# A change to a kernel

A Trainium2 kernel in raw Bass. Each change is traced through the code before it is run; then its result is given, and at the end why.

## The kernel

This version passes the check below. Parts that the changes do not touch are left out, as marked.

~~~python
from contextlib import ExitStack
import concourse.bass as bass
from concourse import mybir
P = 128
F32 = mybir.dt.float32
F32R = mybir.dt.float32r
U32 = mybir.dt.uint32
I32 = mybir.dt.int32
ALU = mybir.AluOpType
ACT = mybir.ActivationFunctionType
AX = mybir.AxisListType
LN_EPS = 1e-5
SCAN_EPS = 1e-12
class Progress:
    def __init__(self, sem, events):
        self.sem, self.events, self.told = sem, events, 0
    def at(self, event, b):
        return self.sem, b * len(self.events) + (self.events.index(event) + 1)
    def done(self, event):
        assert self.events[self.told % len(self.events)] == event, (event, self.events[self.told % len(self.events)])
        self.told += 1
        return self.sem, 1
class Runs:
    def __init__(self, sem, events):
        self.sem, self.events, self.told = sem, events, 0
        self.flat = [(r, e) for r, names in enumerate(events) for e in names]
    def at(self, event, r):
        return self.sem, self.flat.index((r, event)) + 1
    def done(self, event, r):
        assert self.flat[self.told] == (r, event), (self.flat[self.told], r, event)
        self.told += 1
        return self.sem, 1
# ... lines 33 to 37 left out
    def at(self, event, b):
        return self.of(event).at(event, b)
    def done(self, event):
        return self.of(event).done(event)
def moe_hybrid_kernel(nc, x, wqkT, wvT, b_qk, b_v, woT, b_o, W_x, W_dt, b_dt, A_logT, D_skip, W_out, b_out2,
                      gate_w, w1, w2, out):
    NSEQ, L, D = x.shape
    T = L // P
    H = 16
    DH = D // H
    E, _, FF = w1.shape
    FC = FF // P
    R = W_dt.shape[0]
    N = A_logT.shape[0] // D
    SCALE = float(DH) ** -0.5
    assert D == P and T == 2 and FC == 4 and E == 8 and N == 16
# ... lines 54 to 57 left out
    group_of = {ly: [(g, q) for g, n in enumerate(sizes) for q in range(n)] for ly, sizes in GROUPS.items()}
# ... lines 59 to 62 left out
    def blocks_of(ly, g):
        return (slots_of(ly, g) * P - E) // P + E
    def late(b):
        return b >= LATE
# ... lines 67 to 70 left out
    NBS = [blocks_of(*run) for run in RUNS]
    FIRST = [sum(NBS[:r]) for r in range(len(RUNS))]
    NSLOTS = [slots_of(*run) for run in RUNS]
    NB = max(NBS)
    STORES = [-(-n // 4) for n in NBS]
    SEGS = sorted(set(NSLOTS))
    RING = 6
    ZEROS = 2 * -(-NB // (4 * RING))
    CHUNK = [sum(STORES[:r]) for r in range(len(RUNS))]
    EARLY = [RUNS.index(run) for run in ((2, 1), (2, 3), (2, 4))]
# ... lines 81 to 90 stand in the diff
    with ctx:
        def sb(name, shape, dt=F32):
            return ctx.enter_context(nc.sbuf_tensor(name, shape, dt))
        def bank(name):
            return ctx.enter_context(nc.psum_tensor(name, [P, 512], F32))
        def sem(name):
            return ctx.enter_context(nc.semaphore(name))
        ident = sb("ident", [P, P])
        upto = sb("upto", [P, P])
        seg = {n: sb(f"seg{n}", [P, E, n]) for n in SEGS}
        thr = sb("thr", [P, E])
# ... lines 102 to 107 stand in the diff
        ln_eps = sb("ln_eps", [P, 1])
        scan_eps = sb("scan_eps", [P, 1])
        wqk_s = sb("wqk_s", [P, HG, 2, P])
        wv_s = sb("wv_s", [P, P])
        bqk_s = sb("bqk_s", [P, HG, 2])
        bqk_m = sb("bqk_m", [P, HG, 2])
# ... lines 114 to 116 left out
        wx_s = sb("wx_s", [P, R + 2 * N])
        wdt_s = sb("wdt_s", [R, P])
        bdt_s = sb("bdt_s", [P, P])
        Abc = sb("Abc", [P, N * D])
        D_s = sb("D_s", [P, P])
        wout_s = sb("wout_s", [P, P])
        bout_s = sb("bout_s", [P, P])
        gate_s = sb("gate_s", [P, E])
# ... lines 125 to 142 left out
        u_s = sb("u_s", [P, T, P])
        uT = sb("uT", [P, L])
        yTs = sb("yTs", [P, L])
        dlrT = sb("dlrT", [R, L])
        bc_b = sb("bc_b", [P, 2, T, 2 * N])
        dneg = sb("dneg", [P, T, P])
        delta = sb("delta", [P, T, P])
        du_b = sb("du_b", [P, 2, T, P])
        Rs_b = sb("Rs_b", [P, 2, T, P])
# ... lines 152 to 158 stand in the diff
        p_mv = sb("p_mv", [P, T, 2])
        p_lv = sb("p_lv", [P, T])
        p_rs = sb("p_rs", [P, T])
        xnT = {1: sb("p_xnT", [P, L]), 2: sb("q_xnT", [P, L])}
        q_st = sb("q_st", [P, T, 6])
        q_mv = sb("q_mv", [P, T, 2])
        q_lv = sb("q_lv", [P, T])
        q_rs = sb("q_rs", [P, T])
        xnb, top, topi, eb, gbuf, pos, tw = ({} for _ in range(7))
        for ly in (1, 2):
# ... lines 169 to 171 left out
            eb[ly] = sb(f"eb{ly}", [P, len(GROUPS[ly]), NB], I32)
# ... lines 173 to 179 left out
        hot_b = sb("hot", [P, E * GTM * K])
        inc_b = sb("inc", [P, E * GTM * K])
        rk_b = sb("rk", [P, E * GTM * K])
        gt = sb("gt", [P, E, E])
        nb = sb("nb", [P, E])
        iend = sb("iend", [P, E])
        ist = sb("ist", [P, E])
        posf = sb("posf", [P, GTM * K])
        le = sb("le", [P, NB, E])
        cnt = sb("cnt", [P, NB])
# ... lines 190 to 194 left out
        wcat = nc.dram_tensor("wcat", [E, P, 2 * FF], F32).ap()
        xg = [nc.dram_tensor(f"xg{n}", [NB * P, P], F32).ap() for n in range(2)]
# ... lines 197 to 199 left out
        sc = [bank(f"sc_bank{n}") for n in range(4)]
        late_bank = [sc[0][:, 0:512], sc[1][:, 0:512]]
        ma = bank("mix_bank")
# ... lines 203 to 206 left out
        c_pool, c_dve, c_act = sem("const_pool"), sem("const_dve"), sem("const_act")
# ... lines 208 to 218 left out
        def round_of(half, later=0):
# ... lines 220 to 232 left out
        attn_dve = Parts(Progress(sem("attn_ln_dve"), ["st0", "stats0", "stats1", "xn0", "xn"]),
                         Progress(sem("attn_qk_dve"), [f"qk{g}" for g in range(HG)]),
                         Progress(sem("attn_v_dve"), ["v"]),
                         Progress(sem("attn_max_dve"), [f"max{r}" for r in rounds]),
                         Progress(sem("attn_sum_dve"), ["rz", "attsum", "o"]),
                         Progress(sem("attn_out_dve"), ["x1"]))
        attn_act = Parts(Progress(sem("attn_ln_act"), ["ln", "rstd"]),
                         Progress(sem("attn_qk_act"), ["xnT"] + [f"qk{g}" for g in range(HG)]),
                         Progress(sem("attn_exp_act"), [f"exp{r}" for r in rounds]),
                         Progress(sem("attn_out_act"), ["oT"]))
        attn_pe = Parts(Progress(sem("attn_qk_pe"), ["xnT"] + [f"qk{g}" for g in range(HG)]),
                        Progress(sem("attn_v_pe"), ["v"]),
                        Progress(sem("attn_score_pe"), [f"score{r}" for r in rounds]),
                        Progress(sem("attn_out_pe"), ["oT", "out"]))
# ... lines 247 to 253 stand in the diff
                         Progress(sem("scan_exp_act"), ["E0"] + [e for k in chunks for e in [f"L{k}"] + ([f"E{k + 1}"] if k + 1 < CHUNKS else [])
                                                                 + [f"r{k}"]]),
                         Progress(sem("scan_yT_act"), ["yT"]))
        scan_pe = Parts(Progress(sem("scan_pe"), ["uT", "xdbl", "dpre", "R"]),
                        Progress(sem("scan_sum_pe"), [f"S{k}" for k in chunks]),
                        Progress(sem("scan_out_pe"), ["yT", "out"]))
        late_pe = Progress(sem("late_pe"), [f"Y{k}" for k in chunks] + ["out"])
# ... lines 261 to 267 stand in the diff
            prep_dve[ly] = Parts(Progress(sem(f"prep{ly}_dve"), ["st0", "stats0", "stats1", "xn0", "xn"]),
                                 Progress(sem(f"prep{ly}_top_dve"), ["top0", "top1", "topi"]))
            prep_act[ly] = Parts(Progress(sem(f"prep{ly}_act"), ["ln", "rstd"]), Progress(sem(f"prep{ly}_xnT_act"), ["xnT"]))
            prep_pe[ly] = Progress(sem(f"prep{ly}_pe"), ["xnT", "lg"])
            route_dve[ly] = Progress(sem(f"route{ly}_dve"), ROUTE)
            route_act[ly] = Progress(sem(f"route{ly}_act"), ["texp"])
            route_pe[ly] = Progress(sem(f"route{ly}_pe"), ["cnt"])
            comb_dve[ly] = Progress(sem(f"comb{ly}_dve"), ["k0", "x"])
# ... lines 276 to 299 left out
        head, tail_a, front, middle, tail_s = ({} for _ in range(5))
# ... lines 301 to 307 left out
        def final_at(n, half, later=0):
            return [b for p, h, bs in FINAL for b in bs if (n - p) * HALVES + half - h == later]
        def prepared(n):
            early = tail_s.get(n - 1)
            return [(b, 0) for b in [early] if b is not None and not late(b)] + [(b, 2) for b in [tail_s.get(n)] if b is not None and late(b)]
        def routed(n):
            return [(ly, group_of[ly][b][0]) for ly, b in [(1, tail_a.get(n))] + [(2, b) for b, _ in prepared(n)]
# ... lines 315 to 317 left out
        def run_events(n, half):
            events = []
            for r, run in enumerate(RUNS):
# ... lines 321 to 334 left out
        def wait_latest(eng, *uses):
            for progress, event, b in uses:
                if has(b):
                    eng.wait_ge(*progress.at(event, b))
                    return
# ... lines 340 to 347 left out
        def qk_bank(b, g):
            return ma if alone(b) else (ma, mp)[g % 2]
        def by_expert(t, ly, g):
            return t[:, 0:E * slots_of(ly, g)].rearrange("p (e j) -> p e j", e=E)
        def exp_slot(k):
            return rings[:, k % SLOTS]
# ... lines 354 to 360 stand in the diff
            def load_block_weights(r, b):
                ly = RUNS[r][0]
                n = FIRST[r] + b
                if n >= WR:
                    before, at = block_at(n - WR)
                    sp.wait_ge(*run_pe.at(f"dn{at}", before))
                e = sp.value_load(eb[ly][0:1, RUNS[r][1], b:b + 1], min_val=0, max_val=E - 1)
# ... lines 368 to 392 left out
            for e in range(E):
# ... lines 394 to 396 left out
            sp.wait_ge(c_pool, CONSTS)
            for o in range(0, NB, 4 * RING):
                n = min(4 * RING, NB - o)
                for v in xg_v:
                    sp.dma_start(v[:, o:o + n], stage[:, 0:n]).then_inc(s_zero, 16)
            sp.wait_ge(w_cat, 16 * 2 * E)
# ... lines 403 to 430 left out
            sp.wait_ge(s_out, 16 * NSEQ)
        W_ATTN = 16 * 6
        W_SCAN = 16 * 7
        @block.gpsimd
        def _(pool):
            for dst, src in ((wx_s, W_x), (wdt_s, W_dt), (wout_s, W_out)):
                pool.dma_start(dst[:], src).then_inc(w_scan, 16)
            for dst, src in ((bdt_s, b_dt), (Abc, A_logT), (D_s, D_skip), (bout_s, b_out2)):
                pool.dma_start(dst[:], src.partition_broadcast(P)).then_inc(w_scan, 16)
            pool.memset(ident[:], 0.0).then_inc(c_pool, 1)
# ... lines 441 to 446 stand in the diff
            for b in range(NB):
                pool.memset(iotab[:, b:b + 1], float(b)).then_inc(c_pool, 1)
            for n in SEGS:
                pool.memset(seg[n][:, :, 0:1], 0.0).then_inc(c_pool, 1)
                pool.memset(seg[n][:, :, 1:], 1.0).then_inc(c_pool, 1)
# ... lines 452 to 464 stand in the diff
                pool.wait_ge(s_xin[b], 16)
                pool.wait_ge(*attn_dve.at("xn", b))
                pool.tensor_tensor(X[:, b], X[:, b], bo_s[:].unsqueeze(1).broadcast_to([P, T, P]),
                                   ALU.add).then_inc(*attn_pool.done("xb"))
            def scan_exponents(b, k):
                c, s, _ = quarter(k)
                Rs = Rs_b[:, b % 2]
                if k == 0:
                    pool.wait_ge(*scan_act.at("R", b))
                if k < SLOTS:
                    wait_latest(pool, (scan_dve, f"P{k + SLOTS}", b - 1))
                else:
                    pool.wait_ge(*scan_dve.at(f"P{k - SLOTS}", b))
# ... lines 478 to 515 stand in the diff
                    pool.wait_ge(*route_dve[ly].at("pos", g))
                    if r >= 2:
                        for j in range(max(STORES[r - 2] - RING, 0), STORES[r - 2]):
                            pool.wait_ge(*stage_loaded(r - 2, j))
                    else:
                        pool.wait_ge(s_zero, 16 * ZEROS)
                pool.indirect_dma_start(xg[r % 2], bass.IndirectOffsetOnAxis(ap=pos[ly][:, g, n:n + 1], axis=0),
# ... lines 523 to 534 left out
            def phase(n):
                a, c, cm, ct, cn = (m.get(p) for m, p in ((head, n), (front, n), (middle, n), (tail_s, n), (front, n + 1)))
                if n == 0:
                    pool.wait_ge(c_act, 1)
                    pool.tensor_scalar(Abc[:], Abc[:], -1.0, None, ALU.mult).then_inc(c_pool, 1)
                    pool.wait_ge(c_pool, CONSTS + 1)
                for half in range(HALVES):
                    if half == 0 and a is not None:
                        attn_residual(a)
                    if half % 2 == 0 and half >= 2 and cm is not None:
                        pool.wait_ge(*scan_dve.at(f"P{half // 2 - 1}", cm))
                    if half % 2 == 0 and half // 2 + 1 < CHUNKS and cm is not None:
                        scan_exponents(cm, half // 2 + 1)
                    if half == 14 and c is not None:
# ... lines 549 to 564 stand in the diff
                        spread = HALVES if cm is not None else 1
                        for m in range(half * total // spread, min((half + 1) * total // spread, total)):
                            scatter_rows(ly, g, m)
                    if cn is not None and half in GATHER_HALVES:
                        gather_rows(1, cn, half - GATHER_HALVES[0])
                    for m in range(T * K):
# ... lines 571 to 574 left out
        def _(act):
            act.preload_act_table_set("natural_log_exp_and_others")
            act.wait_ge(c_pool, CONSTS)
# ... lines 578 to 582 left out
            def attn_xnT(b):
                act.wait_ge(*attn_pe.at("xnT", b))
                act.activation(a_xnT[:], ma[:, 0:L], ACT.Copy).then_inc(*attn_act.done("xnT"))
# ... lines 586 to 594 left out
            def attn_exp(b, r):
                act.wait_ge(*attn_dve.at(f"max{r}", b))
                s = sc[round_bank(b, r)]
# ... lines 598 to 604 left out
            def scan_uT(b):
                act.wait_ge(*scan_pe.at("uT", b))
                act.activation(uT[:], ma[:, 0:L], ACT.Copy).then_inc(*scan_act.done("uT"))
            def scan_xdbl(b):
                act.wait_ge(*scan_pe.at("xdbl", b))
                act.activation(dlrT[:], ma[0:R, 0:L], ACT.Copy).then_inc(*scan_act.done("dlr"))
                wait_latest(act, (scan_dve, f"X{CHUNKS - 1}", b - 2))
                act.activation(bc_b[:, b % 2], ma[:, L:L + T * 2 * N].rearrange("p (c n) -> p c n", c=T),
                               ACT.Copy).then_inc(*scan_act.done("bc"))
            def scan_softplus(b):
                act.wait_ge(*scan_dve.at("dneg", b))
                act.activation(dneg[:], dneg[:], ACT.Exp).then_inc(*scan_act.done("exp"))
                act.wait_ge(*scan_act.at("exp", b))
                act.activation(dneg[:], dneg[:], ACT.Ln, bias=ones[:, 0:1]).then_inc(*scan_act.done("log"))
            def scan_R(b):
                act.wait_ge(*scan_pe.at("R", b))
                wait_latest(act, (scan_pool, f"arg{CHUNKS - 1}", b - 2))
                act.activation(Rs_b[:, b % 2], ma[:, 0:T * P].rearrange("p (c d) -> p c d", c=T),
                               ACT.Copy).then_inc(*scan_act.done("R"))
            def scan_E(b, k):
                act.wait_ge(*scan_pool.at(f"arg{k}", b))
                act.activation(exp_slot(k), exp_slot(k), ACT.Exp).then_inc(*scan_act.done(f"E{k}"))
            def scan_L(b, k):
                act.wait_ge(*scan_act.at(f"E{k}", b))
# ... lines 629 to 635 stand in the diff
                act.activation(rec_slot(k), rec_slot(k), ACT.Exp, scale=-1.0).then_inc(*scan_act.done(f"r{k}"))
            def scan_yT(b):
                act.wait_ge(*scan_pe.at("yT", b))
                act.activation(yTs[:], ma[:, 0:L], ACT.Copy).then_inc(*scan_act.done("yT"))
            def late_yT(b):
                act.wait_ge(*late_pe.at("Y7", b - LATE))
                act.activation(yTs[:], late_bank[b % 2][:, 0:L], ACT.Copy).then_inc(*late_act.done("yT"))
# ... lines 643 to 659 left out
            def phase(n):
                a, at, c, cm, ct = (m.get(n) for m in (head, tail_a, front, middle, tail_s))
                for half in range(HALVES):
# ... lines 663 to 668 left out
                    if half == 2 and c is not None:
                        rstd(scan_act, scan_dve, c, s_mv, s_lv, s_rs)
# ... lines 671 to 679 left out
                    if half == 5 and ct is not None and late(ct):
                        late_yT(ct)
                    if half == 8 and ct is not None and late(ct):
# ... lines 683 to 693 left out
                    if half == 12 and ct is not None and not late(ct):
                        scan_yT(ct)
                    if half == 14 and ct is not None and not late(ct):
# ... lines 697 to 700 left out
                    if half % 2 == 0 and cm is not None:
                        scan_L(cm, half // 2)
                    if half % 2 == 1 and half < 15 and cm is not None:
                        scan_E(cm, half // 2 + 1)
                    if half % 2 == 1 and cm is not None:
                        scan_r(cm, half // 2)
# ... lines 707 to 720 left out
        def _(dve):
            dve.wait_ge(c_pool, CONSTS)
            dve.tensor_reduce(copy_rows[:], ident[:].rearrange("p (j r d) -> p r j d", j=HG, d=DH), AX.XY,
                              ALU.add).then_inc(c_dve, 1)
            dve.wait_ge(w_attn, W_ATTN)
            dve.tensor_scalar(wqk_s[:, :, 0, :], wqk_s[:, :, 0, :], SCALE, None, ALU.mult).then_inc(c_dve, 1)
            dve.tensor_scalar(bqk_s[:, :, 0], bqk_s[:, :, 0], SCALE, None, ALU.mult).then_inc(c_dve, 1)
            dve.wait_ge(c_dve, 3)
            for n in range(2):
                r = LOW_COPY[n]
                dve.tensor_scalar(bqk_m[:, :, n], bqk_s[:, :, n], copy_rows[:, r:r + 1], None, ALU.mult).then_inc(c_dve, 1)
# ... lines 732 to 739 left out
            def normalise(progress, act_progress, b, mv, rs, dst, events):
                dve.wait_ge(*act_progress.at("rstd", b))
                for c in range(T):
                    dve.tensor_scalar(dst[:, c, :], X[:, b, c, :], mv[:, c, 0:1], rs[:, c:c + 1], ALU.subtract,
                                      ALU.mult).then_inc(*progress.done(events[c]))
# ... lines 745 to 749 left out
            def attn_qk(b, g):
                dve.wait_ge(*attn_act.at(f"qk{g}", b))
                for n in range(2):
                    last = dve.scalar_tensor_tensor(out=qk[:, g, n, :], in0=qk_bank(b, g)[:, n * L:(n + 1) * L],
                                                    scalar=bqk_s[:, g, n:n + 1], in1=qk[:, g, n, :].bitcast(F32), op0=ALU.add,
                                                    op1=ALU.subtract)
                last.then_inc(*attn_dve.done(f"qk{g}"))
            def attn_v(b):
                dve.wait_ge(*attn_pe.at("v", b))
                dve.tensor_tensor(v_b[:, b % 2], mp[:, 0:T * P].rearrange("p (c d) -> p c d", c=T),
                                  bv_s[:].unsqueeze(1).broadcast_to([P, T, P]), ALU.add).then_inc(*attn_dve.done("v"))
            def attn_max(b, r):
                dve.wait_ge(*attn_pe.at(f"score{r}", b))
                dve.tensor_reduce(nmx_b[:, b % 2, :, r], sc[round_bank(b, r)][:].rearrange("p (c m) -> p c m", c=T), AX.X, ALU.max,
                                  negate=True).then_inc(*attn_dve.done(f"max{r}"))
            def attn_out(b):
# ... lines 766 to 768 left out
                dve.tensor_tensor(attsum[:], Z_b[:, b % 2], rz[:], ALU.mult).then_inc(*attn_dve.done("attsum"))
                dve.wait_ge(*attn_dve.at("attsum", b))
                v = v_b[:, b % 2].rearrange("p c (h d) -> p (c h) d", d=DH)
                dve.tensor_tensor(v, v,
                                  attsum[:].rearrange("p c h -> p (c h)").unsqueeze(2).broadcast_to([P, T * H, DH]),
                                  ALU.mult).then_inc(*attn_dve.done("o"))
            def attn_add(b):
                dve.wait_ge(*attn_pe.at("out", b))
                dve.wait_ge(*attn_pool.at("xb", b))
                dve.tensor_tensor(X[:, b], mp[:, 0:T * P].rearrange("p (c d) -> p c d", c=T), X[:, b],
                                  ALU.add).then_inc(*attn_dve.done("x1"))
            def scan_stats(b):
                dve.wait_ge(*comb_dve[1].at("x", b))
                stats(scan_dve, b, s_st, s_mv)
            def scan_norm(b):
                normalise(scan_dve, scan_act, b, s_mv, s_rs, u_s, ("u0", "u"))
            def scan_dpre(b):
                dve.wait_ge(*scan_pe.at("dpre", b))
                dve.tensor_tensor(delta[:], ma[:, 0:T * P].rearrange("p (c d) -> p c d", c=T),
                                  bdt_s[:].unsqueeze(1).broadcast_to([P, T, P]), ALU.add).then_inc(*scan_dve.done("dpre"))
                dve.wait_ge(*scan_dve.at("dpre", b))
                dve.scalar_tensor_tensor(out=dneg[:], in0=delta[:], scalar=-1.0, in1=delta[:], op0=ALU.mult,
                                         op1=ALU.min).then_inc(*scan_dve.done("dneg"))
            def scan_delta(b):
                dve.wait_ge(*scan_act.at("log", b))
                dve.scalar_tensor_tensor(out=delta[:], in0=delta[:], scalar=0.0, in1=dneg[:], op0=ALU.max,
# ... lines 795 to 803 stand in the diff
                    dve.wait_ge(*scan_dve.at("du", b))
                    wait_latest(dve, (scan_pe, f"S{CHUNKS - 1}", b - 1))
# ... lines 806 to 812 stand in the diff
                dve.wait_ge(*scan_pe.at(f"S{k}", b))
                dve.wait_ge(*scan_act.at(f"r{k}", b))
                for n in states:
                    s = slice((n % 4) * D, (n % 4 + 1) * D)
                    last = dve.scalar_tensor_tensor(out=rec_slot(k)[:, s], in0=sc[2 + k % 2][:, s], scalar=bc[:, c, N + n:N + n + 1],
                                                    in1=rec_slot(k)[:, s], op0=ALU.mult, op1=ALU.mult)
                last.then_inc(*scan_dve.done(f"X{k}"))
            def scan_add(b):
                dve.wait_ge(*(late_pe.at("out", b - LATE) if late(b) else scan_pe.at("out", b)))
                dve.wait_ge(*scan_pool.at("xb", b))
                o = late_bank[b % 2][:, L:L + T * P] if late(b) else ma[:, 0:T * P]
                dve.tensor_tensor(X[:, b], o.rearrange("p (c d) -> p c d", c=T), X[:, b],
                                  ALU.add).then_inc(*scan_dve.done("x3"))
            def prep_stats(ly, b):
                dve.wait_ge(*(attn_dve.at("x1", b) if ly == 1 else scan_dve.at("x3", b)))
# ... lines 828 to 833 left out
            def prep_top(ly, b):
# ... lines 835 to 837 left out
                for c in range(T):
                    dve.max(top[ly][:, q * T + c, :], mp[:, L + c * E:L + (c + 1) * E]).then_inc(*pr.done(f"top{c}"))
                dve.wait_ge(*pr.at("top1", b))
                dve.memset(tick[:, 2:3], 0.0)
                for c in range(T):
                    last = dve.max_index(topi[ly][:, q * T + c, :], top[ly][:, q * T + c, :], mp[:, L + c * E:L + (c + 1) * E])
                last.then_inc(*pr.done("topi"))
            def route_hot(ly, g):
# ... lines 846 to 848 left out
                dve.tensor_tensor(tdiff[:, 0:n], top[ly][:, 0:n, 0:K], top[ly][:, 0:n, 0:1].broadcast_to([P, n, K]),
                                  ALU.subtract).then_inc(*ro.done("diff"))
                dve.tensor_tensor(by_expert(hot_b, ly, g).rearrange("p e (c k) -> p e c k", k=K),
                                  topi[ly][:, 0:n, 0:K].unsqueeze(1).broadcast_to([P, E, n, K]),
                                  iota8[:].unsqueeze(2).unsqueeze(3).broadcast_to([P, E, n, K]), ALU.is_equal).then_inc(*ro.done("hot"))
            def route_weights(ly, g):
# ... lines 855 to 857 left out
                dve.tensor_reduce(tsum[:, 0:n], texp[:, 0:n], AX.X, ALU.add).then_inc(*ro.done("sum"))
# ... lines 859 to 861 left out
                dve.tensor_tensor(tw[ly][:, g, 0:n], texp[:, 0:n], trec[:, 0:n].unsqueeze(2).broadcast_to([P, n, K]),
                                  ALU.mult).then_inc(*ro.done("w"))
            def route_slots(ly, g):
                ro = route_dve[ly]
                w = slots_of(ly, g)
                n = E * w
                pre, tot = (mp[:, o:o + n].rearrange("p (e j) -> p e j", e=E) for o in (0, n))
                inc, rk = by_expert(inc_b, ly, g), by_expert(rk_b, ly, g)
                dve.wait_ge(*route_pe[ly].at("cnt", g))
                dve.tensor_tensor_scan(inc_b[:, 0:n], seg[w][:].rearrange("p e j -> p (e j)"), mp[:, n:2 * n],
                                       0.0, ALU.mult, ALU.add).then_inc(*ro.done("inc"))
                dve.wait_ge(*ro.at("inc", g))
                dve.tensor_tensor(gt[:], inc[:, :, w - 1:w].broadcast_to([P, E, E]), thr[:].unsqueeze(1).broadcast_to([P, E, E]),
                                  ALU.is_gt).then_inc(*ro.done("gt"))
                dve.wait_ge(*ro.at("gt", g))
                dve.tensor_reduce(nb[:], gt[:], AX.X, ALU.add).then_inc(*ro.done("nb"))
                dve.wait_ge(*ro.at("nb", g))
                dve.tensor_tensor_scan(iend[:], ones[:, 0:E], nb[:], 0.0, ALU.mult, ALU.add).then_inc(*ro.done("iend"))
# ... lines 880 to 885 left out
                dve.scalar_tensor_tensor(out=rk, in0=ist[:].unsqueeze(2).broadcast_to([P, E, w]), scalar=float(P), in1=rk,
                                         op0=ALU.mult, op1=ALU.add).then_inc(*ro.done("a3"))
            def route_rows(ly, g):
# ... lines 889 to 892 left out
                dve.tensor_tensor(rk, rk, hot, ALU.mult).then_inc(*ro.done("a4"))
                dve.wait_ge(*ro.at("a4", g))
                dve.tensor_reduce(posf[:, 0:w], rk.rearrange("p e j -> p j e"), AX.X, ALU.add).then_inc(*ro.done("posf"))
                dve.wait_ge(*ro.at("posf", g))
                dve.tensor_scalar(pos[ly][:, g, 0:w], posf[:, 0:w], -1.0, None, ALU.add).then_inc(*ro.done("pos"))
                dve.tensor_tensor(le[:], iend[:].unsqueeze(1).broadcast_to([P, NB, E]), iotab[:].unsqueeze(2).broadcast_to([P, NB, E]),
                                  ALU.is_le).then_inc(*ro.done("le"))
                dve.wait_ge(*ro.at("le", g))
                dve.tensor_reduce(cnt[:], le[:], AX.X, ALU.add).then_inc(*ro.done("cnt"))
                dve.wait_ge(*ro.at("cnt", g))
                dve.tensor_scalar(eb[ly][:, g], cnt[:], float(E - 1), None, ALU.min).then_inc(*ro.done("eb"))
            def combine(ly, b):
                cd, (g, q) = comb_dve[ly], group_of[ly][b]
                dve.wait_ge(s_g[ly, b % 2], 16 * T * K * (b // 2 + 1))
                dve.wait_ge(*(attn_dve.at("x1", b) if ly == 1 else scan_dve.at("x3", b)))
                for k in range(K):
                    if k:
                        dve.wait_ge(*cd.at("k0", b))
                    for c in range(T):
                        last = dve.scalar_tensor_tensor(out=X[:, b, c], in0=gbuf[ly][:, b % 2, c, k], scalar=tw[ly][:, g, q * T + c, k:k + 1],
                                                        in1=X[:, b, c], op0=ALU.mult, op1=ALU.add)
# ... lines 914 to 932 left out
            def phase(n):
                a, at, c, cm, ct = (m.get(n) for m in (head, tail_a, front, middle, tail_s))
                for half in range(HALVES):
# ... lines 936 to 983 left out
                    if half == 15 and ct is not None and not late(ct):
                        prep_norm(2, ct)
                    run_outs(n, half)
                    if half % 2 == 1 and cm is not None:
                        scan_inputs(cm, half // 2)
                    if half % 2 == 0 and half >= 4 and cm is not None:
                        scan_weigh(cm, half // 2 - 2)
# ... lines 991 to 1001 left out
        def _(pe):
            pe.wait_ge(c_pool, CONSTS)
# ... lines 1004 to 1007 left out
            def transposes(dst, src, progress, event):
                for c in range(T):
                    last = pe.transpose(dst[:, c * P:(c + 1) * P], src[:, c, :], ident[:])
                last.then_inc(*progress.done(event))
            def ma_free(n):
                if n - 1 in tail_s and not late(tail_s[n - 1]):
                    pe.wait_ge(*scan_dve.at("x3", tail_s[n - 1]))
                elif n - 1 in front:
                    pe.wait_ge(*scan_act.at("R", front[n - 1]))
# ... lines 1017 to 1033 left out
            def attn_xnT(n, b):
                ma_free(n)
                pe.wait_ge(*attn_dve.at("xn", b))
                transposes(ma, a_xn, attn_pe, "xnT")
# ... lines 1038 to 1055 left out
            def attn_scores(b, rs):
# ... lines 1057 to 1062 left out
                for c in range(T):
                    for r in rs:
                        g, j = r // HG, r % HG
                        rows = slice(32 * j, 32 * j + 3 * DH)
                        last = pe.matmul(sc[round_bank(b, r)][:, c * L:(c + 1) * L], qk[rows, g, 0, c * P:(c + 1) * P], qk[rows, g, 1, :],
# ... lines 1068 to 1077 left out
            def attn_proj(b):
                pe.wait_ge(*attn_act.at("oT", b))
                token_products(mp, oTs, wo_s, attn_pe, "out")
            def scan_uT(n, b):
                if n in head:
                    pe.wait_ge(*attn_dve.at("qk2", head[n]))
# ... lines 1084 to 1090 stand in the diff
                for c in range(T):
                    o = L + c * 2 * N
                    last = pe.matmul(ma[:, o:o + 2 * N], uT[:, c * P:(c + 1) * P], wx_s[:, R:R + 2 * N], start=True, stop=True)
# ... lines 1094 to 1105 stand in the diff
                if k >= 2:
                    pe.wait_ge(*scan_dve.at(f"X{k - 2}", b))
                elif b:
                    pe.wait_ge(*scan_dve.at(f"X{k + CHUNKS - 2}", b - 1))
# ... lines 1110 to 1135 stand in the diff
                token_products(late_bank[b % 2][:, L:L + T * P], yTs, wout_s, late_pe, "out")
            def scan_yT(n, b):
                if n in front:
                    pe.wait_ge(*scan_act.at("R", front[n]))
                elif n in head:
# ... lines 1141 to 1148 stand in the diff
            def prep_xnT(n, ly, b):
                if ly == 1:
                    if prepared(n):
                        pe.wait_ge(*prep_dve[2].at("topi", prepared(n)[0][0]))
                elif len(prepared(n)) == 2 and b == prepared(n)[1][0]:
                    pe.wait_ge(*prep_dve[2].at("topi", b - 1))
# ... lines 1155 to 1161 left out
            def prep_logits(ly, b):
                pe.wait_ge(*prep_act[ly].at("xnT", b))
                for c in range(T):
                    last = pe.matmul(mp[:, L + c * E:L + (c + 1) * E], xnT[ly][:, c * P:(c + 1) * P], gate_s[:], start=True, stop=True)
                last.then_inc(*prep_pe[ly].done("lg"))
            def route_counts(n, ly, g):
# ... lines 1168 to 1170 left out
                w = E * slots_of(ly, g)
                h = hot_b[:, 0:w]
                pe.matmul(mp[:, 0:w], upto[:], h, start=True, stop=True)
                pe.matmul(mp[:, w:2 * w], ones[:], h, start=True, stop=True).then_inc(*route_pe[ly].done("cnt"))
            def block_T(r, b):
# ... lines 1176 to 1182 left out
                pe.transpose(hb[b % 2][:, 0:P], stage[:, stage_slot(r, b)], ident[:]).then_inc(*run_pe.done(f"T{b}", r))
            def block_up(r, b):
# ... lines 1185 to 1187 left out
                for k in range(FC):
                    f = slice(k * P, (k + 1) * P)
                    last = pe.matmul(hb[b % 2][:, f], wring[:, n % WR, 0, f], xT[:, b % 2], start=True, stop=True)
                last.then_inc(*run_pe.done(f"up{b}", r))
            def block_down(r, b):
                n = FIRST[r] + b
                pe.wait_ge(*run_act.at(f"h{b}", r))
                for k in range(FC):
                    f = slice(k * P, (k + 1) * P)
# ... lines 1197 to 1209 left out
            def phase(n):
                a, at, c, cm, ct = (m.get(n) for m in (head, tail_a, front, middle, tail_s))
                for half in range(HALVES):
# ... lines 1213 to 1228 left out
                    if half == 6 and ct is not None and late(ct):
# ... lines 1230 to 1241 left out
                    if half == 12 and ct is not None and not late(ct):
                        scan_yT(n, ct)
                    if half == 13 and ct is not None and not late(ct):
# ... lines 1245 to 1251 left out
                    if half % 2 == 0 and half > 0 and cm is not None:
                        scan_sums(cm, half // 2 - 1)
                    if half in (0, 2, 4) and ct is not None and late(ct):
                        late_sum(ct, 5 + half // 2)
                    if half % 2 == 0 and half >= 6 and cm is not None and late(cm):
                        late_sum(cm, half // 2 - 3)
# ... lines 1258 to 1265 left out
def kernel(**inputs):
# ... lines 1267 to 1271 left out
    D = a["L0_attn_a_x"].shape[-1]
# ... lines 1273 to 1304 left out
~~~

## The check

Each version is built for the chip and then run in the instruction-level simulator with its race detector on. The run must end, and the outputs must be finite and agree with the reference within bounds. A version can fail by a data race, a semaphore race, a deadlock, NaN or inf, wrong values, a read of memory that it has not written, or a refusal by the build. The simulator fills memory that was never written with NaN and refuses most reads of bytes that still belong to an earlier tile.

## Change 1, to the kernel above

~~~diff
--- before.py
+++ after.py
@@ -81,10 +81,11 @@
     WR = 4
     SCAN_FIRST = 9
     LATE = 7
-    CONSTS = 6 + 2 * E + NB + 1 + 2 * len(SEGS) + 3
+    CONSTS = 9 + 2 * E + NB + 1 + 2 * len(SEGS) + 6
     HG = 4
     LOW_COPY = (2, 1)
     CHUNKS = T * N * D // 512
+    EDGE = slice(P - 32, P)
     x_v = x.rearrange("b (c p) d -> b p c d", p=P)
     out_v = out.rearrange("b (c p) d -> b p c d", p=P)
     ctx = ExitStack()
@@ -102,6 +103,9 @@
         iotab = sb("iotab", [P, NB])
         after = sb("after", [P, P])
         ones = sb("ones", [P, P])
+        upfrom = sb("upfrom", [P, P])
+        below = sb("below", [P, P])
+        flip = sb("flip", [P, P])
         iota8 = sb("iota8", [P, E])
         tick = sb("tick", [P, 3])
         copy_rows = sb("copy_rows", [P, 4])
@@ -152,7 +156,7 @@
         SLOTS, REC_SLOTS = 4, 8
         rings = sb("rings", [P, SLOTS + REC_SLOTS, 4 * D])
         Pw = sb("Pw", [P, T, N * D])
-        ysum = sb("ysum", [P, 4 * D])
+        ysum = sb("ysum", [P, T, 4 * D])
         y_b = sb("y_b", [P, 2, T, P])
         uD_b = sb("uD_b", [P, 2, T, P])
         p_st = sb("p_st", [P, T, 6])
@@ -247,7 +251,7 @@
         attn_pool = Progress(sem("attn_pool"), ["xb"])
         chunks = range(CHUNKS)
         scan_dve = Parts(Progress(sem("scan_dve"), ["st0", "stats0", "stats1", "u0", "u", "dpre", "dneg", "delta", "du"]),
-                         Progress(sem("scan_in_dve"), [f"P{k}" for k in chunks]),
+                         Progress(sem("scan_in_dve"), [e for k in chunks for e in ([f"P{k}"] if k % T == 0 else [f"own{k}", f"P{k}"])]),
                          Progress(sem("scan_out_dve"), [f"X{k}" for k in chunks]),
                          Progress(sem("scan_add_dve"), ["x3"]))
         scan_act = Parts(Progress(sem("scan_act"), ["ln", "rstd", "uT", "dlr", "bc", "exp", "log", "R"]),
@@ -261,7 +265,7 @@
         late_act = Progress(sem("late_act"), ["yT"])
         scan_pool = Parts(Progress(sem("scan_pool"), ["uD", "xb"]),
                           Progress(sem("scan_arg_pool"), [f"arg{k}" for k in chunks]),
-                          Progress(sem("scan_add_pool"), ["add1", "add2", "add3", "half0", "y0", "add5", "add6", "add7", "half1", "y1", "yD"]))
+                          Progress(sem("scan_add_pool"), ["add2", "add3", "add4", "add5", "add6", "half0", "y0", "add7", "half1", "y1"]))
         ROUTE = ["diff", "hot", "sum", "rec", "w", "inc", "gt", "nb", "iend", "ist", "a1", "a2", "a3", "a4", "posf", "pos", "le", "cnt", "eb"]
         prep_dve, prep_act, prep_pe, route_dve, route_act, route_pe, comb_dve = ({} for _ in range(7))
         for ly in (1, 2):
@@ -354,7 +358,8 @@
         def rec_slot(k):
             return rings[:, SLOTS + k]
         def quarter(k):
-            return k // 4, slice((k % 4) * 512, (k % 4 + 1) * 512), range((k % 4) * 4, (k % 4) * 4 + 4)
+            q = k // T
+            return k % T, slice(q * 512, (q + 1) * 512), range(q * 4, q * 4 + 4)
         block = ctx.enter_context(nc.Block())
         @block.sync
         def _(sp):
@@ -441,6 +446,9 @@
             pool.memset(upto[:], 1.0).then_inc(c_pool, 1)
             pool.memset(after[:], 1.0).then_inc(c_pool, 1)
             pool.memset(ones[:], 1.0).then_inc(c_pool, 1)
+            pool.memset(flip[:], 0.0).then_inc(c_pool, 1)
+            pool.memset(upfrom[:], 1.0).then_inc(c_pool, 1)
+            pool.memset(below[:], 1.0).then_inc(c_pool, 1)
             for e in range(E):
                 pool.memset(iota8[:, e:e + 1], float(e)).then_inc(c_pool, 1)
                 pool.memset(thr[:, e:e + 1], float(P * e)).then_inc(c_pool, 1)
@@ -452,13 +460,19 @@
             pool.memset(stage[:], 0.0).then_inc(c_pool, 1)
             pool.memset(ln_eps[:], LN_EPS).then_inc(c_pool, 1)
             pool.memset(scan_eps[:], SCAN_EPS).then_inc(c_pool, 1)
-            pool.wait_ge(c_pool, CONSTS - 3)
+            pool.wait_ge(c_pool, CONSTS - 6)
             pool.affine_select(out=ident[:], in_=ident[:], compare_op=ALU.not_equal, fill=1.0, base=0,
                                pattern=[[-1, P]], channel_multiplier=1).then_inc(c_pool, 1)
             pool.affine_select(out=upto[:], in_=upto[:], compare_op=ALU.is_ge, fill=0.0, base=0,
                                pattern=[[1, P]], channel_multiplier=-1).then_inc(c_pool, 1)
             pool.affine_select(out=after[:], in_=after[:], compare_op=ALU.is_gt, fill=0.0, base=0,
                                pattern=[[-1, P]], channel_multiplier=1).then_inc(c_pool, 1)
+            pool.affine_select(out=flip[:], in_=flip[:], compare_op=ALU.not_equal, fill=1.0, base=1 - P,
+                               pattern=[[1, P]], channel_multiplier=1).then_inc(c_pool, 1)
+            pool.affine_select(out=upfrom[:], in_=upfrom[:], compare_op=ALU.is_ge, fill=0.0, base=0,
+                               pattern=[[-1, P]], channel_multiplier=1).then_inc(c_pool, 1)
+            pool.affine_select(out=below[:], in_=below[:], compare_op=ALU.is_gt, fill=0.0, base=0,
+                               pattern=[[1, P]], channel_multiplier=-1).then_inc(c_pool, 1)
             pool.wait_ge(w_attn, W_ATTN)
             pool.wait_ge(w_scan, W_SCAN)
             def attn_residual(b):
@@ -478,38 +492,32 @@
                 pool.tensor_tensor(exp_slot(k).rearrange("p (n d) -> p n d", d=D), Rs[:, c].unsqueeze(1).broadcast_to([P, 4, D]),
                                    Abc[:, s].rearrange("p (n d) -> p n d", d=D), ALU.mult).then_inc(*scan_pool.done(f"arg{k}"))
             def scan_sum(b, k):
-                c = k // 4
+                c = k % T
+                total = ysum[:, c]
                 pool.wait_ge(*scan_dve.at(f"X{k}", b))
-                if k % 4 == 1:
-                    if c:
-                        pool.wait_ge(*scan_pool.at("y0", b))
-                    else:
-                        wait_latest(pool, (scan_pool, "y1", b - 1))
-                    pool.tensor_tensor(ysum[:], rec_slot(k - 1), rec_slot(k), ALU.add).then_inc(*scan_pool.done(f"add{k}"))
+                if k // T == 1:
+                    wait_latest(pool, (scan_pool, f"y{c}", b - 1))
+                    pool.tensor_tensor(total, rec_slot(k - T), rec_slot(k), ALU.add).then_inc(*scan_pool.done(f"add{k}"))
                     return
-                pool.wait_ge(*scan_pool.at(f"add{k - 1}", b))
-                pool.tensor_tensor(ysum[:], ysum[:], rec_slot(k), ALU.add).then_inc(*scan_pool.done(f"add{k}"))
-                if k % 4 == 3:
+                pool.wait_ge(*scan_pool.at(f"add{k - T}", b))
+                pool.tensor_tensor(total, total, rec_slot(k), ALU.add).then_inc(*scan_pool.done(f"add{k}"))
+                if k + T >= CHUNKS:
                     pool.wait_ge(*scan_pool.at(f"add{k}", b))
-                    pool.tensor_tensor(ysum[:, 0:2 * D], ysum[:, 0:2 * D], ysum[:, 2 * D:4 * D],
+                    pool.tensor_tensor(total[:, 0:2 * D], total[:, 0:2 * D], total[:, 2 * D:4 * D],
                                        ALU.add).then_inc(*scan_pool.done(f"half{c}"))
                     pool.wait_ge(*scan_pool.at(f"half{c}", b))
                     wait_latest(pool, (scan_pe, "yT", b - 2))
-                    pool.tensor_tensor(y_b[:, b % 2, c], ysum[:, 0:D], ysum[:, D:2 * D], ALU.add).then_inc(*scan_pool.done(f"y{c}"))
+                    pool.tensor_tensor(y_b[:, b % 2, c], total[:, 0:D], total[:, D:2 * D], ALU.add).then_inc(*scan_pool.done(f"y{c}"))
             def scan_rest(b):
                 pool.wait_ge(*scan_dve.at("u", b))
                 if late(b - 2):
                     pool.wait_ge(*late_pe.at("Y7", b - 2 - LATE))
                 else:
-                    wait_latest(pool, (scan_pool, "yD", b - 2))
+                    wait_latest(pool, (scan_pe, "yT", b - 2))
                 pool.tensor_tensor(uD_b[:, b % 2], u_s[:], D_s[:].unsqueeze(1).broadcast_to([P, T, P]),
                                    ALU.mult).then_inc(*scan_pool.done("uD"))
                 pool.tensor_tensor(X[:, b], X[:, b], bout_s[:].unsqueeze(1).broadcast_to([P, T, P]),
                                    ALU.add).then_inc(*scan_pool.done("xb"))
-            def scan_skip(b):
-                pool.wait_ge(*scan_pool.at("y1", b))
-                y = y_b[:, b % 2]
-                pool.tensor_tensor(y, y, uD_b[:, b % 2], ALU.add).then_inc(*scan_pool.done("yD"))
             def scatter_rows(ly, g, n):
                 r = RUNS.index((ly, g))
                 if n == 0:
@@ -549,16 +557,11 @@
                         scan_exponents(c, 0)
                     if half == 0 and ct is not None:
                         pool.wait_ge(*scan_dve.at(f"P{CHUNKS - 1}", ct))
-                    if half == 0 and ct is not None and not late(ct):
-                        scan_sum(ct, 5)
-                    if half == 2 and ct is not None and not late(ct):
-                        scan_sum(ct, 6)
-                    if half == 4 and ct is not None and not late(ct):
-                        scan_sum(ct, 7)
-                        scan_skip(ct)
+                    if half in (0, 2, 4) and ct is not None and not late(ct):
+                        scan_sum(ct, 5 + half // 2)
                     if half == 6 and c is not None:
                         scan_rest(c)
-                    if half in (8, 10, 12) and cm is not None and not late(cm):
+                    if half in (10, 12, 14) and cm is not None and not late(cm):
                         scan_sum(cm, half // 2 - 3)
                     for ly, g in scatter_of(n):
                         total = slots_of(ly, g)
@@ -629,7 +632,7 @@
                 if late(b - 1):
                     act.wait_ge(*late_pe.at(f"Y{k}", b - 1 - LATE))
                 else:
-                    wait_latest(act, (scan_pool, f"add{k + (k % 4 == 0)}", b - 1))
+                    wait_latest(act, (scan_pool, f"add{k if k >= T else k + T}", b - 1))
                 act.activation(rec_slot(k), exp_slot(k), ACT.Ln, bias=scan_eps[:]).then_inc(*scan_act.done(f"L{k}"))
             def scan_r(b, k):
                 act.wait_ge(*scan_act.at(f"L{k}", b))
@@ -795,9 +798,11 @@
                                          op1=ALU.add).then_inc(*scan_dve.done("delta"))
                 dve.wait_ge(*scan_dve.at("delta", b))
                 wait_latest(dve, (scan_dve, f"P{CHUNKS - 1}", b - 2))
-                dve.tensor_tensor(du_b[:, b % 2], delta[:], u_s[:], ALU.mult).then_inc(*scan_dve.done("du"))
+                dve.tensor_tensor(du_b[:, b % 2, 0], delta[:, 0], u_s[:, 0], ALU.mult)
+                dve.wait_ge(*scan_pe.at("dpre", b))
+                dve.tensor_tensor(du_b[:, b % 2, 1], delta[:, 1], ma[:, 3 * P:4 * P], ALU.mult).then_inc(*scan_dve.done("du"))
             def scan_inputs(b, k):
-                c, _, states = quarter(k)
+                c, s, states = quarter(k)
                 bc, du = bc_b[:, b % 2], du_b[:, b % 2]
                 dve.wait_ge(*scan_act.at(f"L{k}", b))
                 if k == 0:
@@ -806,7 +811,14 @@
                 for n in states:
                     e = exp_slot(k)[:, (n % 4) * D:(n % 4 + 1) * D]
                     last = dve.scalar_tensor_tensor(out=Pw[:, c, n * D:(n + 1) * D], in0=e, scalar=bc[:, c, n:n + 1], in1=du[:, c, :], op0=ALU.mult, op1=ALU.mult)
-                last.then_inc(*scan_dve.done(f"P{k}"))
+                if c == 0:
+                    last.then_inc(*scan_dve.done(f"P{k}"))
+                    return
+                last.then_inc(*scan_dve.done(f"own{k}"))
+                dve.wait_ge(*scan_pe.at(f"S{k - 1}", b))
+                dve.wait_ge(*scan_dve.at(f"own{k}", b))
+                dve.scalar_tensor_tensor(out=Pw[EDGE, c, s], in0=sc[2 + (k - 1) % 2][EDGE], scalar=ident[EDGE, P - 1:P], in1=Pw[EDGE, c, s],
+                                         op0=ALU.mult, op1=ALU.add).then_inc(*scan_dve.done(f"P{k}"))
             def scan_weigh(b, k):
                 c, _, states = quarter(k)
                 bc = bc_b[:, b % 2]
@@ -1084,7 +1096,8 @@
                 else:
                     ma_free(n)
                 pe.wait_ge(*scan_dve.at("u", b))
-                transposes(ma, u_s, scan_pe, "uT")
+                pe.transpose(ma[:, 0:P], u_s[:, 0, :], ident[:])
+                pe.matmul(ma[:, P:2 * P], u_s[:, 1, :], flip[:], start=True, stop=True).then_inc(*scan_pe.done("uT"))
             def scan_xdbl(b):
                 pe.wait_ge(*scan_act.at("uT", b))
                 pe.matmul(ma[0:R, 0:L], wx_s[:, 0:R], uT[:], start=True, stop=True)
@@ -1094,12 +1107,13 @@
                 last.then_inc(*scan_pe.done("xdbl"))
             def scan_dpre(b):
                 pe.wait_ge(*scan_act.at("bc", b))
+                pe.matmul(ma[:, 3 * P:4 * P], flip[:], u_s[:, 1, :], start=True, stop=True)
                 token_products(ma, dlrT, wdt_s, scan_pe, "dpre")
             def scan_R(b):
-                pe.wait_ge(*scan_dve.at("delta", b))
+                pe.wait_ge(*scan_dve.at("du", b))
                 pe.matmul(ma[:, 0:P], after[:], delta[:, 0, :], start=True, stop=False)
                 pe.matmul(ma[:, 0:P], ones[:], delta[:, 1, :], start=False, stop=True)
-                pe.matmul(ma[:, P:2 * P], after[:], delta[:, 1, :], start=True, stop=True).then_inc(*scan_pe.done("R"))
+                pe.matmul(ma[:, P:2 * P], below[:], delta[:, 1, :], start=True, stop=True).then_inc(*scan_pe.done("R"))
             def scan_sums(b, k):
                 c, s, _ = quarter(k)
                 pe.wait_ge(*scan_dve.at(f"P{k}", b))
@@ -1110,26 +1124,21 @@
                 else:
                     before, last = bank_users[2 + k][-1]
                     pe.wait_ge(*attn_act.at(f"exp{last}", before))
-                products = [(upto, Pw[:, c, s])]
-                if c == 1:
-                    products += [(ones, Pw[:, 0, s])]
-                for m, (w, v) in enumerate(products):
-                    last = pe.matmul(sc[2 + k % 2][:], w[:], v, start=(m == 0), stop=(m == len(products) - 1))
-                last.then_inc(*scan_pe.done(f"S{k}"))
+                pe.matmul(sc[2 + k % 2][:], (upto, upfrom)[c][:], Pw[:, c, s], start=True, stop=True).then_inc(*scan_pe.done(f"S{k}"))
             def late_sum(b, k):
-                c = k // 4
+                c = k % T
                 y = late_bank[b % 2][:, c * P:(c + 1) * P]
                 if k == 0:
                     if late(b - 2):
                         pe.wait_ge(*scan_dve.at("x3", b - 2))
                     else:
                         pe.wait_ge(*attn_act.at(f"exp{ROUNDS - 1}", NSEQ - 1))
-                if k % 4 == 0:
+                if k < T:
                     pe.wait_ge(*scan_pool.at("uD", b))
                     pe.matmul(y, uD_b[:, b % 2, c], ident[:], start=True, stop=False)
                 pe.wait_ge(*scan_dve.at(f"X{k}", b))
                 for n in range(4):
-                    last = pe.matmul(y, rec_slot(k)[:, n * D:(n + 1) * D], ident[:], start=False, stop=(k % 4 == 3 and n == 3))
+                    last = pe.matmul(y, rec_slot(k)[:, n * D:(n + 1) * D], (ident, flip)[c][:], start=False, stop=(k + T >= CHUNKS and n == 3))
                 last.then_inc(*late_pe.done(f"Y{k}"))
             def late_proj(b):
                 pe.wait_ge(*late_act.at("yT", b - LATE))
@@ -1141,8 +1150,13 @@
                     pe.wait_ge(*attn_dve.at("qk2", head[n]))
                 else:
                     ma_free(n)
-                pe.wait_ge(*scan_pool.at("yD", b))
-                transposes(ma, y_b[:, b % 2], scan_pe, "yT")
+                pe.wait_ge(*scan_pool.at("uD", b))
+                pe.wait_ge(*scan_pool.at("y1", b))
+                for c in range(T):
+                    y = ma[:, c * P:(c + 1) * P]
+                    pe.matmul(y, uD_b[:, b % 2, c], ident[:], start=True, stop=False)
+                    last = pe.matmul(y, y_b[:, b % 2, c], (ident, flip)[c][:], start=False, stop=True)
+                last.then_inc(*scan_pe.done("yT"))
             def scan_proj(b):
                 pe.wait_ge(*scan_act.at("yT", b))
                 token_products(ma, yTs, wout_s, scan_pe, "out")
~~~

### Trace

1. The diff, hunk by hunk.
 - Constants: `CONSTS` grows by 6; `EDGE` is partitions 96..127.
 - New SBUF tiles: `upfrom`, `below`, `flip`, each [128,128].
 - `ysum` becomes [P, T, 512].
 - `scan_in_dve` gains `own{k}` for odd k.
 - `scan_add_pool` becomes add2..add6, half0, y0, add7, half1, y1; `yD` goes.
 - `quarter(k)` alternates: c = k % 2, q = k // 2.
 - Pool: three memsets, three selects; `scan_sum` reindexed; `scan_skip` removed; `uD` wait moved to `yT`; call halves moved.
 - ACT: `scan_L` waits on new add names.
 - DVE: `du` split in two, the second half reading `ma[:, 384:512]`; an edge add reads `sc[2]`.
 - PE: `uT`, `dpre`, `R`, `scan_sums`, `late_sum` and `scan_yT` use `flip`, `below`, `upfrom`.

2. Constants. Memsets of `flip`, `upfrom` and `below` give three increments and the selects three more, so 6→9 and 3→6 match, and `wait_ge(c_pool, CONSTS - 6)` covers every memset. `flip` keeps 0 where p + i − 127 ≠ 0 and takes 1 on the antidiagonal. `upfrom` keeps p ≥ i; `below` keeps i > p. All are written before the CONSTS wait of the PE releases. Closed.

3. Is the reversed chunk 1 consistent? `uT` columns 128..255 are u₁ᵀ·flip, reversed tokens, so dlr, B, C and dpre of chunk 1 are reversed. `du` multiplies delta₁ by flipᵀ·u₁, also reversed. R for chunk 1 needs later tokens, which in reversed order are k < m, and `below` has that. S needs earlier-or-equal tokens, k ≥ m, and `upfrom` has that. Chunk 0's total is row 127 of S{k−1}; it is added to Pw row 127, the first token of chunk 1, and `upfrom` carries it to every m. The scalar `ident[EDGE, 127:128]` is 1 on partition 127 alone. The algebra holds.

4. `du` and the bank `ma`. The flip product occupies columns 384..511; `bc` used 256..319 and was read before, by `pe.wait_ge(*scan_act.at("bc", b))`. The flip matmul precedes the products that signal `dpre`, and matmuls complete in program order. Does R overwrite the bank while `du` reads it? `scan_R` now waits on `du`. The operand mix is one PSUM and one SBUF tensor, legal for the Vector engine. Closed.

5. The edge add. For k = 1 DVE signals own1, waits S0 and own1, then reads `sc[2]` and `Pw`. One tensor input is PSUM; the SBUF inputs and output start at partition 96. Event order own1, P1 matches the list P0, own1, P1, P2, own3... Can PE rewrite `sc[2]` meanwhile? S2 waits P2, counted after P1. S1 waits P1 and so sees the edited row. Closed.

6. Does the new wait cycle? DVE issues `scan_inputs(k)` at half 2k+1; PE issues S{k−1} at half 2k. S{k−1} needs P{k−1} from half 2k−1 and X{k−3}, which `scan_weigh` issues at half 2k−2. For k = 7: P7 at half 15, S6 at PE half 14, X4 at DVE half 12. All precede. PE lines between are partly left out; the printed ones show no cycle.

7. Pool sums. Calls run k = 2, 3, 4 at halves 10, 12, 14 and k = 5, 6, 7 at halves 0, 2, 4 of the next phase. The increments are add2, add3, add4, add5, add6, half0, y0, add7, half1, y1, exactly the list. add2 reads slots 0 and 2 after X2, whose count includes X0. `scan_L` for k = 0, 1 waits add2, add3; for k ≥ 2 it waits add{k}. Each names the reader of that slot. `ysum[:, c]` is reused after y{c} of b−1. Closed.

8. `scan_yT`. For c = 0 the `uD` product starts and the `y_b` product adds; only then does c = 1 start. The start of c = 1 clears written bits of the bank, but the c = 0 group has no further add. `uD_b` and `y_b` are guarded by `yT` of b−2. Closed.

9. `late_sum`, another place where groups share a bank. y is `late_bank[b % 2][:, c*128:(c+1)*128]`, so both c lie in one 2 KiB bank and all four quadrants. Before, k = 0..3 completed chunk 0, then k = 4 opened chunk 1. Now c = k % T, and `if k < T:` opens chunk 0 at k = 0 and chunk 1 at k = 1, while chunk 0 continues at k = 2, 4, 6. Does the second start harm the first?

10. Run by hand, b = 7 (bank `sc[1]`). At k = 0, `pe.matmul(y, uD_b[:, b % 2, c], ident[:], start=True, stop=False)` overwrites columns 0..127 and sets their bits; four `start=False` products add states 0..3. At k = 1 the same line with start=True targets columns 128..255. The Trainium skill (PSUM) states that such a matmul clears the bits of the whole 2 KiB bank on the quadrants written, not just its own columns. Columns 0..127 keep data but have clear bits. Chunk 1 then adds its four products correctly.

11. At k = 2, n = 0, `start=False` meets clear bits on columns 0..127: it overwrites. The uD skip term and states 0..3 of chunk 0 are lost. n = 1..3 set and add normally, and k = 4, 6 add. Chunk 0 therefore ends with states 4..15 and no skip term. Chunk 1 is intact because no start follows k = 1. The skill's section on PSUM says that this raises no error, only wrong numbers.

12. Does anything rescue it? `late_yT` copies columns 0..255 after Y7 into `yTs`, and `late_proj` then `scan_add` put the result into X. Nothing re-adds the skip term. PE program order is fixed: halves 6, 8, 10 issue k = 0, 1, 2, and waits on X{k} cannot reorder them. The values are finite, as partial sums of written data.

13. Is a late sequence ever run? NSEQ is read from `x.shape`, whose number is not printed. `LATE = 7`, the two late banks and the progress `late_pe` indicate sequences with b ≥ 7. The sequences below 7 take `scan_sum` and are right.

14. Weighing. Ordering, counts and the reversal algebra close. The interleaved accumulation groups in `late_bank` fail on every schedule in which a late sequence exists: the first 128 tokens lose the D-skip term and a quarter of the states. That should exceed the bounds after the projection and the layer-2 routing that follows. A build or simulator objection to two open groups is less likely than silent loss. The forecast is finite wrong values in the late sequences.

Verdict before the run: it gives wrong values (chance of passing: 5 in 100).

### Result

The version deadlocked.

~~~text
DeadlockException: Deadlock detected!
simulate(): machine quiescent with 18 timeline(s) still parked — deadlock:
  Core 0: PL waits for PE, PE waits for ACT, ACT waits for PL.
  Core 0: PL is stuck at I-3510 (TensorTensor, kernel.py:517): scan_out_pe (Sem167) is 0 and must be >= 1. PE I-14469 (Matmult, kernel.py:1158) would add 1, but comes 36 instructions after I-14421, wh
~~~

## Trying a fix

Pool holds at I-3510, line 517, the `uD` product. `scan_out_pe >= 1` is `yT` of sequence 0, so b = 2. Adder I-14469, line 1158, is in PE's `scan_yT`; the text about I-14421 is cut. Pool reaches `scan_rest` at half 6, PE `scan_yT(ct)` at half 12, likely of one phase. Held Pool withholds `arg5` from half 8, ACT stops at `E5`, and PE likely waits on ACT before its 36 further instructions. The change replaced Pool's own `yD` by `yT`. Two `uD_b` slots need the write after that read: half 14 supplies it without space. `u_s` must then not be overwritten before that later `uD` has read it. The other `y_b` wait names an earlier phase. Steps 9 to 11 correctly found a separate fault in `late_sum`; only k = 0 may start that bank.

~~~diff
--- before.py
+++ after.py
@@ -560,5 +560,5 @@
                     if half in (0, 2, 4) and ct is not None and not late(ct):
                         scan_sum(ct, 5 + half // 2)
-                    if half == 6 and c is not None:
+                    if half == 14 and c is not None:
                         scan_rest(c)
                     if half in (10, 12, 14) and cm is not None and not late(cm):
@@ -785,4 +785,5 @@
                 stats(scan_dve, b, s_st, s_mv)
             def scan_norm(b):
+                wait_latest(dve, (scan_pool, "uD", b - 1))
                 normalise(scan_dve, scan_act, b, s_mv, s_rs, u_s, ("u0", "u"))
             def scan_dpre(b):
@@ -1136,5 +1137,5 @@
                 if k < T:
                     pe.wait_ge(*scan_pool.at("uD", b))
-                    pe.matmul(y, uD_b[:, b % 2, c], ident[:], start=True, stop=False)
+                    pe.matmul(y, uD_b[:, b % 2, c], ident[:], start=(k == 0), stop=False)
                 pe.wait_ge(*scan_dve.at(f"X{k}", b))
                 for n in range(4):
~~~

At half 14 Pool has issued `arg5` to `arg7` and the next `arg0`, so ACT and PE can reach `yT` before Pool waits for it. The added DVE wait names the preceding sequence and orders the `u_s` rewrite. Counts and space stay the same. Chunk 1 overwrites through clear bits at k = 1, leaving chunk 0's bits set. The main risk is a left-out schedule line or another fault hidden by the deadlock; a pass is more likely. Chance of passing: 76 in 100.

The patched version stopped with an error in the simulator.

~~~text
RuntimeError: I-15669: start=False matmul into sc_bank1 outside an open accumulation group in that PSUM bank (none started, already stopped, or the data belongs to another group): missing start=True?
~~~

### A second try, on top of the first

The first deadlock no longer shows and the run reaches PE I-15669; the first patch's `late_sum` line fell short. The message names `sc_bank1`, `late_bank[1]`, so b is odd. Only columns 0..127 were started at k = 0; columns 128..255 had no start. Also k = 6 would stop chunk 0 before k = 7 adds to chunk 1. A second start would lose chunk 0's sums. The repair has to supply one group over both chunks. `iota8[:, 0:1]` is constant zero: broadcast over 256 columns it opens the group and closes it after k = 7, and every product between adds. `scan_yT` finishes each group first and needs no change.

~~~diff
--- before.py
+++ after.py
@@ -1135,10 +1135,15 @@
                     else:
                         pe.wait_ge(*attn_act.at(f"exp{ROUNDS - 1}", NSEQ - 1))
+                both, zeros = late_bank[b % 2][:, 0:L], iota8[:, 0:1].broadcast_to([P, L])
+                if k == 0:
+                    pe.matmul(both, ident[:], zeros, start=True, stop=False)
                 if k < T:
                     pe.wait_ge(*scan_pool.at("uD", b))
-                    pe.matmul(y, uD_b[:, b % 2, c], ident[:], start=(k == 0), stop=False)
+                    pe.matmul(y, uD_b[:, b % 2, c], ident[:], start=False, stop=False)
                 pe.wait_ge(*scan_dve.at(f"X{k}", b))
                 for n in range(4):
-                    last = pe.matmul(y, rec_slot(k)[:, n * D:(n + 1) * D], (ident, flip)[c][:], start=False, stop=(k + T >= CHUNKS and n == 3))
+                    last = pe.matmul(y, rec_slot(k)[:, n * D:(n + 1) * D], (ident, flip)[c][:], start=False, stop=False)
+                if k == CHUNKS - 1:
+                    last = pe.matmul(both, ident[:], zeros, start=False, stop=True)
                 last.then_inc(*late_pe.done(f"Y{k}"))
             def late_proj(b):
~~~

The opening product writes zeros and sets the bits of all 256 columns, so both chunks add inside one open group. The closing one adds zero and stops all of them before `Y7`, whose count stays one per sequence. The bank's free wait still precedes the opening. Risks are the zero-step moving operand, a group rule that rejects partial column ranges, and a further fault behind this one; a pass remains likelier than not. Chance of passing: 77 in 100.

The patched version passed the check.

The run confirms the moved `scan_rest` and the one group over 256 columns together; it was not run on a chip. `scan_norm`'s wait was never tested alone. It gives up the early `uD` and `xb`, and adds two zero products per late sequence. The first try guessed at left-out phase maps and PE waits. The second try's "has to supply one group over both chunks" is too strict: finishing one chunk's group before the other opens, as the code before the change did, also meets the simulator's rule.

## Why change 1 failed

The rule comes from the code: an in-order engine must not wait for an event whose producer needs that engine's later instructions. Before the change the reader of `uD_b` for the sequences below 7 was Pool itself, and `yD` of b − 2 was signalled by `scan_skip(ct)` at half 4, ahead of `scan_rest(c)`. The message reports that PE waits for ACT; the wait that makes this link stands in left-out lines. By the same waits it would hang on a chip too (not run).

The second run showed another rule, the simulator's, as the message puts it: here a `start=False` product must belong to an accumulation group that is open in its bank. The message gives no line, so it does not tell whether the k = 1 product outside chunk 0's columns or a k = 7 product after the stop at k = 6 was refused; the second try removes both. Separate chunk groups met it while chunk 0 finished before chunk 1 began. By the Trainium skill's PSUM page, a chip overwrites where the bit is clear and adds where it is set, so the first try's single start should give right sums there. Against the first try, the second one's zero products only satisfy the simulator's rule; on a chip they should change no sum. The original second start would still lose chunk 0's.

The trace in hindsight. Step 8 went wrong: "`uD_b` and `y_b` are guarded by `yT` of b−2. Closed." It tested whether the guard protected the data and not whether the event could arrive. Steps 6 and 7 traced DVE, PE and the sums, but no step placed Pool's moved wait beside its half. The printed code had `if half == 6 and c is not None:` with `scan_rest(c)`, and `scan_yT` at half 12.

Steps 9 to 11 hold by the Trainium skill's PSUM page. Step 14 ranked that fault first, yet the deadlock stopped the run at the reuse wait for sequence 0's `yT`, before any late sum. Its claim that the ordering closes repeats the miss of step 8. It also rated a simulator objection to open groups less likely than silent loss. The second run met such an objection, but to a `start=False` product of the first try, not to the original second start. The patched version opens and closes one group over both chunks. The wrong values that steps 9 to 11 foretell were not run.

To carry over. When a buffer's reader moves to another engine, compare where the waiting engine issues its reuse wait with where the new reader is issued in the same pipeline phase; if the reader needs the waiter's later output, issue the write later, with its source kept safe until then, or deepen the buffer.
